# Deformable convolution, softmax and linear attention, and mixture-of-experts layers on images

A Trainium2 kernel in raw Bass, and a series of changes to it. Each change is traced through the code, then its result is given.

Each engine runs its own program in one block and loops four times over two images, one for each slot. SP loads an image into `xc[s]`; PE does the convolution, the attention products and the expert products; ACT and DVE empty PSUM and do the softmax, norm and gating work; Pool computes the reciprocal square roots; ACT stores the result from `xo`, which is the same buffer as `qT`. PSUM is used as five banks or bank pairs, "0", "1", "2", "3a" and "3b": PE takes one through `claim`, which waits on a `free` semaphore, and the reader gives it back through `released` or by adding to that semaphore itself. All other handovers are counted on named semaphores that are never reset, with cumulative targets, most of them from `at` (two slots per iteration) and `at4` (four instances per iteration). DVE adds a few increments to some semaphores before its loop, so that the first waits on them pass.

## The inputs

The reference program's inputs, by name, type and shape:

~~~text
x: float32 [8, 128, 32, 32]
L0_conv_offset_w: float32 [18, 128, 3, 3]
L0_conv_offset_b: float32 [18]
L0_conv_weight: float32 [128, 128, 3, 3]
L0_conv_bias: float32 [128]
L1_conv_Wq: float32 [16, 128]
L1_conv_bq: float32 [16]
L1_conv_Wk: float32 [16, 128]
L1_conv_bk: float32 [16]
L1_conv_Wv: float32 [128, 128]
L1_conv_bv: float32 [128]
L1_conv_Wo: float32 [128, 128]
L1_conv_bo: float32 [128]
L2_attn_Wq: float32 [128, 128]
L2_attn_bq: float32 [128]
L2_attn_Wk: float32 [128, 128]
L2_attn_bk: float32 [128]
L2_attn_Wv: float32 [128, 128]
L2_attn_bv: float32 [128]
L2_ffn_gate_w: float32 [128, 8]
L2_ffn_gate_b: float32 [8]
L2_ffn_W1: float32 [8, 128, 256]
L2_ffn_b1: float32 [8, 256]
L2_ffn_W2: float32 [8, 256, 128]
L2_ffn_b2: float32 [8, 128]
L3_attn_W_qkv: float32 [384, 128]
L3_attn_b_qkv: float32 [384]
L3_attn_kln_w: float32 [16, 1, 8]
L3_attn_kln_b: float32 [16, 1, 8]
L3_attn_vln_w: float32 [16, 1, 8]
L3_attn_vln_b: float32 [16, 1, 8]
L3_attn_W_proj: float32 [128, 128]
L3_attn_b_proj: float32 [128]
L3_ffn_gate_w: float32 [128, 8]
L3_ffn_gate_b: float32 [8]
L3_ffn_W1: float32 [8, 128, 256]
L3_ffn_b1: float32 [8, 256]
L3_ffn_W2: float32 [8, 256, 128]
L3_ffn_b2: float32 [8, 128]
~~~

## The kernel

This version passes the check below. Parts that the changes do not touch are left out, as marked.

~~~python
from contextlib import ExitStack
import concourse.bass as bass
from concourse import mybir
F32 = mybir.dt.float32
BF16 = mybir.dt.bfloat16
ALU = mybir.AluOpType
ACT = mybir.ActivationFunctionType
AX = mybir.AxisListType
P = 128
B = 8
HW = 32
N = HW * HW
NT = N // P
C = 128
TAPS = 9
NOFF = 2 * TAPS
D1 = C // 8
E = 8
HID = 256
HC = HID // P
HEADC = 8
SLOTS = 2
ROWS = P // HW
GN_EPS, LN_EPS, HEAD_EPS = 1e-5, 1e-5, 1e-5
TOEP = N + (NT - 1) * P
LIMIT = 384
def near_pieces():
    return [(c, max(0, P * (c - 1)), min(N, P * (c + 2))) for c in range(NT)]
def far_pieces():
    out = []
    for c, lo, hi in near_pieces():
        for a, b in ((0, lo), (hi, N)):
            while a < b:
                out.append((c, a, min(b, a + LIMIT)))
                a += LIMIT
    return out
PASSES = [near_pieces(), far_pieces()]
PIECES = TAPS * sum(len(p) for p in PASSES)
RING = 4
def layout():
    early = dict(ident=(P, P), grp=(P, P), kvmask=(P, P), base=(NOFF, N), yneg=(P, NT), xneg=(P, 1),
                 offw=(C, TAPS * NOFF), offb=(NOFF, 1), w0=(C, TAPS * C), b0=(C, 1),
                 wq1=(C, D1), wk1=(C, D1), bq1=(D1, 1), bk1=(D1, 1), wv1=(C, C), bv1=(P, C), wo1=(C, C), bo1=(P, C))
    late = dict(wq2=(C, C), wk2=(C, C), bq2=(C, 1), bk2=(C, 1), wv2=(C, C), bv2=(P, C), toep=(P, TOEP),
                low=(P, E * E),
                wq3=(C, C), bq3=(C, 1), wkv3=(C, 2 * C), bkv3=(P, 2 * C), lnw3=(P, 2 * C), lnb3=(P, 2 * C),
                wp3=(C, C), bp3=(P, C))
    for f in "ab":
        late.update({"gw" + f: (C, E), "gb" + f: (P, E), "w1" + f: (C, E * HID), "b1" + f: (P, E * HC),
                     "w2" + f: (P, E * HC * C), "b2" + f: (NT * E, NT * C)})
    return early, late
def columns(part):
    at, out = 0, {}
    for name, (p, n) in part.items():
        out[name] = (at, p, n)
        at += n
    return out, at
def build(nc, x, sel_in, early_in, late_in, out):
# ... lines 59 to 61 left out
    with ExitStack() as ctx:
        def sb(name, shape, dt=F32):
            return ctx.enter_context(nc.sbuf_tensor(name, shape, dt))
        sems = {}
        def sem(name):
            if name not in sems:
                sems[name] = ctx.enter_context(nc.semaphore(name))
            return sems[name]
        early_sb, late_sb = sb("early_sb", [P, en]), sb("late_sb", [P, ln])
        def const(name):
            tile, cols = (early_sb, ecols) if name in ecols else (late_sb, lcols)
            at, p, n = cols[name]
            return tile[0:p, at:at + n]
# ... lines 75 to 94 left out
        pos, rest = prob[0:NOFF, 0:N], prob[0:NOFF, N:2 * N]
        dist = sb("dist", [P, 2 * RING * LIMIT])
        ay = [dist[:, r * LIMIT:(r + 1) * LIMIT] for r in range(RING)]
        hat = [dist[:, (RING + r) * LIMIT:(RING + r + 1) * LIMIT] for r in range(RING)]
        prT = [dist[:, r * N:(r + 1) * N].rearrange("p (a b) -> p a b", a=NT) for r in range(2)]
        mhalf = sb("mhalf", [P, NT])
# ... lines 101 to 112 left out
        cw = [sb(f"cw{s}", [P, NT, E]) for s in range(SLOTS)]
        cwT = [sb(f"cwT{s}", [NT * E, P]) for s in range(SLOTS)]
        wins, ties = (prob[:, r * NT * E * E:(r + 1) * NT * E * E].rearrange("p (a b c) -> p a b c", a=NT, b=E)
                      for r in range(2))
        bqs = sb("bqs", [P, 1])
        hm = [sb(f"hm{s}", [P, NT * 32]) for s in range(SLOTS)]
        kvm = [sb(f"kvm{s}", [P, P]) for s in range(SLOTS)]
        xo = qT
        pair = [ctx.enter_context(nc.psum_tensor(f"pair{i}", [P, N], F32)) for i in range(4)]
        BANKS = ("0", "1", "2", "3a", "3b")
        p3 = {"3a": pair[3][:, 0:512], "3b": pair[3][:, 512:1024]}
        def released(ins, bank):
            return ins.then_inc(sem("free" + bank), 1)
        def at(i, s, k, c):
            return i * (SLOTS * k) + (s * k + c)
        def at4(i, inst, k, c):
            return i * (4 * k) + (inst * k + c)
        UNITS = E * HC
        block = ctx.enter_context(nc.Block())
        @block.sync
        def _(sp):
            sp.dma_start(early_sb[:, :], early_in).then_inc(sem("early_loaded"), 16)
            sp.dma_start(sel[:, :], sel_in).then_inc(sem("early_loaded"), 16)
            with sp.Fori(0, B // SLOTS) as i:
                for s in range(SLOTS):
                    sp.wait_ge(sem(f"x_used{s}"), i)
                    sp.dma_start(xc[s][:, :], x[i * SLOTS + s].rearrange("c h w -> c (h w)")).then_inc(sem(f"x_loaded{s}"), 16)
        @block.gpsimd
        def _(pool):
            pool.memset(mhalf[:, :], -0.5).then_inc(sem("mhalf_set"), 1)
            pool.memset(xpad[:, :, :], 0.0)
            pool.drain().then_inc(sem("pads_zero"), 1)
            pool.wait_ge(sem("mhalf_set"), 1)
            def rsqrt(i, s, which, width):
                pool.wait_ge(sem(which + "_var"), at(i, s, 1, 1))
                pool.tensor_tensor(rstd[s][:, 0:width], var[s][:, 0:width], mhalf[:, 0:width],
                                   ALU.pow).then_inc(sem(which + "_rstd"), 1)
            with pool.Fori(0, B // SLOTS) as i:
                for which, width in (("gn0", 1), ("gn1", 1), ("ln2", NT), ("lnf2", NT), ("ln3", NT), ("lnf3", NT)):
                    for s in range(SLOTS):
                        rsqrt(i, s, which, width)
                        if which == "ln3":
                            pool.wait_ge(sem("ln3_tn"), at(i, s, 1, 1))
                            pool.tensor_tensor(tok[s][:, :, :], tok[s][:, :, :], tn[s][:, :, :],
                                               ALU.add).then_inc(sem("tok3_res"), 1)
        @block.tensor
        def _(pe):
            uses = dict.fromkeys(BANKS, 0)
            totals = {"0": 60, "1": 92, "2": 108, "3a": 70, "3b": 60}
            def claim(i, bank):
                pe.wait_ge(sem("free" + bank), i * totals[bank] + uses[bank])
                uses[bank] += 1
            def gn(i, s, which):
                for c in range(2):
                    pe.wait_ge(sem(which + "_stat"), at(i, s, 2, c + 1))
                    claim(i, "3a")
                    pe.matmul(p3["3a"][:, 0:1], grp, gst[s][:, c:c + 1], start=True, stop=True)\
                        .then_inc(sem(which + "_group"), 1)
            def l0(i, s):
                pe.wait_ge(sem("xpad_set"), at(i, s, 1, 1))
                claim(i, "2")
                for h in range(2):
                    for k in range(TAPS):
                        ky, kx = divmod(k, 3)
                        last = pe.matmul(pair[2][0:NOFF, h * 512:h * 512 + 512], const("offw")[:, k * NOFF:(k + 1) * NOFF],
                                         xpad[:, ky + 16 * h:ky + 16 * h + 16, kx:kx + HW],
                                         start=(k == 0), stop=(k == TAPS - 1))
                last.then_inc(sem("off_ready"), 1)
                for g in range(3 * NT):
                    c, third = divmod(g, 3)
                    bank = ("3a", "3b")[g % 2]
                    claim(i, bank)
                    pe.matmul(p3[bank][:, 0:384], xn[s][:, c * P:(c + 1) * P],
                              const("w0")[:, third * 384:(third + 1) * 384], start=True, stop=True)\
                        .then_inc(sem("z_ready"), 1)
                pe.wait_ge(sem("offs_split"), at(i, s, 3, 3))
                def spread(k):
                    for bank, r in ((1, 2 * k + 1), (2, 2 * k)):
                        claim(i, str(bank))
                        for h in range(2):
                            last = pe.matmul(pair[bank][:, h * 512:(h + 1) * 512], sel[:, r * P:(r + 1) * P],
                                             offs[:, h * 512:(h + 1) * 512], start=True, stop=True)
                        last.then_inc(sem("spread"), 1)
# ... lines 196 to 201 left out
                for m, (p, k) in enumerate(order):
                    for q, (c, lo, hi) in enumerate(PASSES[p]):
                        if q == len(PASSES[p]) - 2 * RING and m + 1 < len(order):
                            spread(order[m + 1][1])
                        pe.wait_ge(sem("hat_ready"), at(i, s, PIECES, n + 1) + RING)
                        for a, b in ((lo, min(hi, 512)), (max(lo, 512), hi)):
                            if a < b:
                                bank = a // 512
                                last = pe.matmul(pair[0][:, a:b], z[:, c, k, :], hat[n % RING][:, a - lo:b - lo],
                                                 start=bank not in opened, stop=m == len(order) - 1,
                                                 skip_group_check=True)
                                opened.add(bank)
                        last.then_inc(sem("hat_used"), 1)
                        n += 1
            def project(i, s, bank, w, src, m, done):
                claim(i, str(bank))
                for h in range(2):
                    last = pe.matmul(pair[bank][0:m, h * 512:(h + 1) * 512], w, src[:, h * 512:(h + 1) * 512],
                                     start=True, stop=True)
                last.then_inc(sem(done), 1)
            def tiles(i, s, bank, src, w, done):
                claim(i, str(bank))
                for j in range(NT):
                    last = pe.matmul(pair[bank][:, j * P:(j + 1) * P], src[:, j * P:(j + 1) * P], w, start=True, stop=True)
                last.then_inc(sem(done), 1)
            def transposes(i, s, bank, src, done):
                claim(i, str(bank))
                for j in range(NT):
                    last = pe.transpose(pair[bank][:, j * P:(j + 1) * P], src[:, j, :], ident)
                last.then_inc(sem(done), 1)
            def core(i, s, inst, rows):
                for j in range(NT + 2):
                    if j < NT:
                        bank = j % 2
                        claim(i, str(bank))
                        for h in range(2):
                            last = pe.matmul(pair[bank][:, h * 512:(h + 1) * 512], qT[s][0:rows, j * P:(j + 1) * P],
                                             kT[s][0:rows, h * 512:(h + 1) * 512], start=True, stop=True)
                        last.then_inc(sem("energy"), 1)
                    if 1 <= j <= NT:
                        jj = j - 1
                        if inst < 2:
                            pe.wait_ge(sem("prob_exp"), at4(i, inst, NT, jj + 1))
                        else:
                            pe.wait_ge(sem("prob_biased"), at(i, s, NT, jj + 1))
                        transposes(i, s, 2, pr[jj % 2].rearrange("p (a b) -> p a b", a=NT), "prob_T")
                    if j >= 2:
                        jj = j - 2
                        bank = ("3a", "3b")[jj % 2]
                        pe.wait_ge(sem("probT_kept"), at4(i, inst, NT, jj + 1))
                        claim(i, bank)
                        for m in range(NT):
                            last = pe.matmul(p3[bank][:, 0:P], prT[jj % 2][:, m, :], vt[s][:, m, :],
                                             start=(m == 0), stop=(m == NT - 1))
                        last.then_inc(sem("pv"), 1)
            def l1(i, s):
                pe.wait_ge(sem("gn1_xn"), at(i, s, 1, 1))
                project(i, s, 0, const("wq1"), xn[s], D1, "proj1")
                project(i, s, 1, const("wk1"), xn[s], D1, "proj1")
                tiles(i, s, 2, xn[s], const("wv1"), "proj1")
                pe.wait_ge(sem("qk1_kept"), at(i, s, 2, 2))
                pe.wait_ge(sem("v1_kept"), at(i, s, 1, 1))
                core(i, s, s, D1)
            def l1_out(i, s):
                pe.wait_ge(sem("o_kept"), at4(i, s, NT, NT))
                transposes(i, s, 2, tn[s], "att1_T")
                pe.wait_ge(sem("y1_kept"), at(i, s, 1, 1))
                claim(i, "0")
                for j in range(NT):
                    pe.matmul(pair[0][:, j * P:(j + 1) * P], xn[s][:, j * P:(j + 1) * P], const("wo1"), start=True, stop=False)
                    last = pe.matmul(pair[0][:, j * P:(j + 1) * P], xc[s][:, j * P:(j + 1) * P], ident, start=False, stop=True)
                last.then_inc(sem("tok1"), 1)
            def ln_T(i, s, which):
                pe.wait_ge(sem(which + "_tn"), at(i, s, 1, 1))
                transposes(i, s, 2, tn[s], which + "_T")
                pe.wait_ge(sem(which + "_tnT"), at(i, s, 1, 1))
            def l2(i, s):
                ln_T(i, s, "ln2")
                project(i, s, 0, const("wq2"), tnT[s], C, "proj2")
                project(i, s, 1, const("wk2"), tnT[s], C, "proj2")
                tiles(i, s, 2, tnT[s], const("wv2"), "proj2")
                pe.wait_ge(sem("qk2_kept"), at(i, s, 2, 2))
                pe.wait_ge(sem("v2_kept"), at(i, s, 1, 1))
                core(i, s, 2 + s, C)
            def ffn(i, s, inst, which, f):
                ln_T(i, s, which)
                claim(i, "3a")
                for j in range(NT):
                    last = pe.matmul(p3["3a"][:, j * E:(j + 1) * E], tnT[s][:, j * P:(j + 1) * P], const("gw" + f),
                                     start=True, stop=True)
                last.then_inc(sem("gate"), 1)
                def hidden(e):
                    for h in range(HC):
                        col = e * HID + h * P
                        project(i, s, (HC * e + h) % 2, const("w1" + f)[:, col:col + P], tnT[s], P, "hidden")
                def pair_claim(q):
                    if q % 2:
                        claim(i, "3a")
                        claim(i, "3b")
                    else:
                        claim(i, "2")
                    return pair[2 + q % 2]
                def back(e, q):
                    pe.wait_ge(sem("gelu"), at4(i, inst, UNITS, HC * (e + 1)))
                    dst = pair_claim(q)
                    for j in range(NT):
                        for h in range(HC):
                            w = (e * HC + h) * C
                            last = pe.matmul(dst[:, j * P:(j + 1) * P], hid[(HC * e + h) % 4][:, j * P:(j + 1) * P],
                                             const("w2" + f)[:, w:w + C], start=(h == 0), stop=(h == HC - 1))
                    last.then_inc(sem("expert"), 1)
                hidden(0)
                hidden(1)
                pe.wait_ge(sem("cw"), at4(i, inst, 1, 1))
                claim(i, "3b")
                pe.matmul(p3["3b"][0:NT * E, 0:P], cw[s][:, :, :].rearrange("p a b -> p (a b)"), ident, start=True, stop=True)\
                    .then_inc(sem("cw_T"), 1)
                back(0, 0)
                hidden(2)
                pe.wait_ge(sem("cwT_kept"), at4(i, inst, 1, 1))
                dst = pair_claim(1)
                for j in range(NT):
                    last = pe.matmul(dst[:, j * P:(j + 1) * P], cwT[s][:, :], const("b2" + f)[:, j * C:(j + 1) * C],
                                     start=True, stop=True)
                last.then_inc(sem("bias2"), 1)
                for e in range(1, E):
                    back(e, e + 1)
                    if e + 2 < E:
                        hidden(e + 2)
            def l3(i, s):
                ln_T(i, s, "ln3")
                project(i, s, 0, const("wq3"), tnT[s], C, "q3")
                for g in range(2):
                    claim(i, str(1 + g))
                    for j in range(4):
                        t0 = (4 * g + j) * P
                        last = pe.matmul(pair[1 + g][:, j * 256:(j + 1) * 256], tnT[s][:, t0:t0 + P], const("wkv3"),
                                         start=True, stop=True)
                    last.then_inc(sem("kv3"), 1)
            def l3_out(i, s):
                kvs = kv[s].rearrange("p (a b) -> p a b", a=NT)
                pe.wait_ge(sem("kv3_normed"), at(i, s, 1, 1))
                claim(i, "3a")
                for j in range(NT):
                    last = pe.matmul(p3["3a"][:, 0:P], kvs[:, j, 0:C], kvs[:, j, C:2 * C], start=(j == 0), stop=(j == NT - 1))
                last.then_inc(sem("state3"), 1)
                pe.wait_ge(sem("state3_kept"), at(i, s, 1, 1))
                pe.wait_ge(sem("q3_kept"), at(i, s, 1, 1))
                project(i, s, 0, kvm[s][:, :], qT[s], P, "read3")
                pe.wait_ge(sem("ret3_kept"), at(i, s, 1, 1))
                tiles(i, s, 1, kT[s], const("wp3"), "proj3")
            def finish(i, s):
                pe.wait_ge(sem("tok_final"), at(i, s, 1, 1))
                transposes(i, s, 2, tok[s], "final_T")
            pe.wait_ge(sem("early_loaded"), 32)
            with pe.Fori(0, B // SLOTS) as i:
# ... lines 358 to 378 left out
                for s in range(SLOTS):
                    finish(i, s)
            assert uses == totals, uses
        @block.scalar
        def _(act):
            def copy_out(i, s, bank, dst, ready, value, done, **kw):
                act.wait_ge(sem(ready), value)
                src = pair[bank][0:dst.shape[0], :]
                released(act.activation(dst, src, ACT.Identity if kw else ACT.Copy, **kw), str(bank))
                return act.drain().then_inc(sem(done), 1)
            def l0(i, s):
# ... lines 390 to 401 left out
                    act.activation(offs[32 * part:32 * part + NOFF, :], src, ACT.Copy).then_inc(sem("offs_split"), 1)
                n = 0
                m = 0
                for p in range(len(PASSES)):
                    for k in range(TAPS):
                        act.wait_ge(sem("spread"), at(i, s, 4 * TAPS, 2 * m + 1))
                        released(act.activation(hx[m % 2], pair[1][:, :], ACT.Abs, bias=const("xneg")), "1")
                        act.wait_ge(sem("spread"), at(i, s, 4 * TAPS, 2 * m + 2))
                        for c, lo, hi in PASSES[p]:
                            act.wait_ge(sem("hat_ready"), at(i, s, PIECES, n + 1))
                            act.activation(ay[n % RING][:, 0:hi - lo], pair[2][:, lo:hi], ACT.Abs,
                                           bias=const("yneg")[:, c:c + 1]).then_inc(sem("ay_ready"), 1)
                            n += 1
                        act.drain().then_inc(sem("free2"), 1)
                        m += 1
            def core(i, s, inst):
                for j in range(NT + 1):
                    if j < NT:
                        act.wait_ge(sem("nmax"), at4(i, inst, NT, j + 1))
                        act.activation(pr[j % 2], pair[j % 2][:, :], ACT.Exp, bias=nmax[s][:, j:j + 1],
                                       accum_out=rsum[s][:, j:j + 1]).then_inc(sem(f"free{j % 2}"), 1)
                        act.drain().then_inc(sem("prob_exp"), 1)
                    if j >= 1:
                        jj = j - 1
                        act.wait_ge(sem("prob_T"), at4(i, inst, NT, jj + 1))
                        act.wait_ge(sem("pv"), at4(i, inst, NT, jj))
                        released(act.activation(prT[jj % 2].rearrange("p a b -> p (a b)"), pair[2][:, :], ACT.Copy), "2")
                        act.drain().then_inc(sem("probT_kept"), 1)
            def l1(i, s):
                act.wait_ge(sem(f"stored{s}"), 16 * i)
                for n, (dst, bias) in enumerate(((qT, "bq1"), (kT, "bk1"))):
                    copy_out(i, s, n, dst[s][0:D1, :], "proj1", at(i, s, 3, n + 1), "qk1_kept", bias=const(bias))
                core(i, s, s)
            def ln_T(i, s, which):
                copy_out(i, s, 2, tnT[s][:, :], which + "_T", at(i, s, 1, 1), which + "_tnT")
            def l2(i, s):
                ln_T(i, s, "ln2")
                copy_out(i, s, 0, qT[s][:, :], "proj2", at(i, s, 3, 1), "qk2_kept", bias=bqs[:, 0:1], scale=float(C) ** -0.5)
                copy_out(i, s, 1, kT[s][:, :], "proj2", at(i, s, 3, 2), "qk2_kept", bias=const("bk2"))
                core(i, s, 2 + s)
            def ffn(i, s, inst, which, f):
                ln_T(i, s, which)
                def gelu(u):
                    if u % HC == 0:
                        act.wait_ge(sem("expert"), at4(i, inst, E, u // HC))
                    act.wait_ge(sem("hidden"), at4(i, inst, UNITS, u + 1))
                    act.activation(hid[u % 4], pair[u % 2][:, :], ACT.Gelu, bias=const("b1" + f)[:, u:u + 1])\
                        .then_inc(sem(f"free{u % 2}"), 1)
                    act.drain().then_inc(sem("gelu"), 1)
                for u in range(4):
                    gelu(u)
                act.wait_ge(sem("logits"), at4(i, inst, 1, 1))
                act.activation(lg[s][:, :, :], lg[s][:, :, :], ACT.Exp).then_inc(sem("gate_exp"), 1)
                for u in range(4, UNITS):
                    gelu(u)
            def l3(i, s):
                ln_T(i, s, "ln3")
                copy_out(i, s, 0, qT[s][:, :], "q3", at(i, s, 1, 1), "q3_kept", bias=const("bq3"))
            def l3_norm(i, s):
                act.wait_ge(sem("kv3_centred"), at(i, s, 1, 1))
                act.activation(prob[:, :], kv[s], ACT.Square).then_inc(sem("kv3_squared"), 1)
                act.wait_ge(sem("kv3_sumsq"), at(i, s, 1, 1))
                act.activation(hm[s][:, :], hm[s][:, :], ACT.Sqrt, scale=1.0 / (HEADC - 1)).then_inc(sem("kv3_std"), 1)
            def l3_gelu(i, s):
                act.wait_ge(sem("p3_biased"), at(i, s, 1, 1))
                act.activation(tn[s][:, :, :], tn[s][:, :, :], ACT.Gelu).then_inc(sem("p3_gelu"), 1)
            def finish(i, s):
                act.wait_ge(sem("final_T"), at(i, s, 1, 1))
                released(act.activation(xo[s][:, :], pair[2][:, :], ACT.Copy), "2")
                act.drain().then_inc(sem("xo_ready"), 1)
                act.wait_ge(sem("xo_ready"), at(i, s, 1, 1))
                act.dma_start(out[i * SLOTS + s].rearrange("c h w -> c (h w)"), xo[s][:, :]).then_inc(sem(f"stored{s}"), 16)
            act.dma_start(late_sb[:, :], late_in).then_inc(sem("late_loaded"), 16)
            act.wait_ge(sem("early_loaded"), 32)
            act.wait_ge(sem("pads_zero"), 1)
            act.wait_ge(sem("seeded"), 1)
            with act.Fori(0, B // SLOTS) as i:
                for s in range(SLOTS):
                    l0(i, s)
                for s in range(SLOTS):
                    l1(i, s)
                act.wait_ge(sem("late_loaded"), 16)
                act.mul(bqs[:, :], const("bq2"), float(C) ** -0.5)
                act.drain()
                for s in range(SLOTS):
                    l2(i, s)
                for s in range(SLOTS):
                    ffn(i, s, s, "lnf2", "a")
                for s in range(SLOTS):
                    l3(i, s)
                for s in range(SLOTS):
                    l3_norm(i, s)
                for s in range(SLOTS):
                    l3_gelu(i, s)
                for s in range(SLOTS):
                    ffn(i, s, 2 + s, "lnf3", "b")
                for s in range(SLOTS):
                    finish(i, s)
            for s in range(SLOTS):
                act.wait_ge(sem(f"stored{s}"), 16 * B // SLOTS)
        @block.vector
        def _(dve):
            def over_tiles(row, n=NT):
                return row.rearrange("p (a b) -> p a b", a=1).to_broadcast([row.shape[0], n, row.shape[1]])
            def inner(col, n):
                return col.rearrange("p (a b) -> p a b", b=1).to_broadcast([P, col.shape[1], n])
            def gn(i, s, which):
                for h in range(2):
                    dve.bn_stats(bst[s][:, 6 * h:6 * h + 6], xc[s][:, 512 * h:512 * h + 512])
                dve.drain()
                dve.bn_aggr(mv[s][:, 0, :], bst[s][:, 0:12])
                dve.drain()
                dve.tensor_copy(gst[s][:, 0:1], mv[s][:, 0, 0:1]).then_inc(sem(which + "_stat"), 1)
                dve.wait_ge(sem(which + "_group"), at(i, s, 2, 1))
                released(dve.tensor_copy(gst[s][:, 2:3], p3["3a"][:, 0:1]), "3a")
                dve.drain()
                dve.tensor_tensor(gst[s][:, 3:4], mv[s][:, 0, 0:1], gst[s][:, 2:3], ALU.subtract)
                dve.drain()
                dve.scalar_tensor_tensor(gst[s][:, 1:2], gst[s][:, 3:4], gst[s][:, 3:4], mv[s][:, 0, 1:2],
                                         ALU.mult, ALU.add).then_inc(sem(which + "_stat"), 1)
                dve.wait_ge(sem(which + "_group"), at(i, s, 2, 2))
                released(dve.tensor_scalar(var[s][:, 0:1], p3["3a"][:, 0:1], GN_EPS, None, ALU.add), "3a")
                dve.drain().then_inc(sem(which + "_var"), 1)
                dve.wait_ge(sem(which + "_rstd"), at(i, s, 1, 1))
                dve.scalar_tensor_tensor(nmr[s][:, 0:1], gst[s][:, 2:3], -1.0, rstd[s][:, 0:1], ALU.mult, ALU.mult)
                dve.drain()
                dve.tensor_scalar(xn[s][:, :], xc[s][:, :], rstd[s][:, 0:1], nmr[s][:, 0:1], ALU.mult, ALU.add)\
                    .then_inc(sem(which + "_xn"), 1)
            def l0(i, s):
# ... lines 531 to 548 left out
                def cut(n):
                    p, k, c, lo, hi = order[n]
                    dve.wait_ge(sem("ay_ready"), at(i, s, PIECES, n + 1))
                    if n == 0 or order[n - 1][:2] != (p, k):
                        m = p * TAPS + k
                        dve.tensor_scalar(hx[m % 2], hx[m % 2], 1.0, 0.0, ALU.subtract, ALU.min)
                    dve.tensor_scalar(ay[n % RING][:, 0:hi - lo], ay[n % RING][:, 0:hi - lo], 1.0, 0.0, ALU.subtract, ALU.min)
                cut(0)
                for n, (p, k, c, lo, hi) in enumerate(order):
                    if n + 1 < len(order):
                        cut(n + 1)
                    dve.drain()
                    dve.wait_ge(sem("hat_used"), at(i, s, PIECES, n + 1))
                    m = p * TAPS + k
                    dve.tensor_tensor(hat[n % RING][:, 0:hi - lo], ay[n % RING][:, 0:hi - lo], hx[m % 2][:, lo:hi],
                                      ALU.mult).then_inc(sem("hat_ready"), 1)
                dve.wait_ge(sem("hat_used"), at(i, s, PIECES, PIECES) + RING)
                released(dve.scalar_tensor_tensor(xc[s][:, :], pair[0][:, :], const("b0"), xc[s][:, :], ALU.add, ALU.add), "0")
                dve.drain()
            def core(i, s, inst):
                for j in range(NT + 3):
                    if j < NT:
                        dve.wait_ge(sem("energy"), at4(i, inst, NT, j + 1))
                        dve.tensor_reduce(nmax[s][:, j:j + 1], pair[j % 2][:, :], AX.X, ALU.max, negate=True)\
                            .then_inc(sem("nmax"), 1)
                    if inst >= 2 and 1 <= j <= NT:
                        jj = j - 1
                        off = (NT - 1 - jj) * P
                        dve.wait_ge(sem("prob_exp"), at4(i, inst, NT, jj + 1))
                        dve.tensor_tensor_reduce(out=pr[jj % 2], in0=pr[jj % 2], in1=const("toep")[:, off:off + N],
                                                 scale=1.0, scalar=0.0, op0=ALU.mult, op1=ALU.add,
                                                 accum_out=rsum[s][:, jj:jj + 1])
                        dve.drain().then_inc(sem("prob_biased"), 1)
                    if j >= 3:
                        jj = j - 3
                        bank = ("3a", "3b")[jj % 2]
                        dve.wait_ge(sem("pv"), at4(i, inst, NT, jj + 1) + 1)
                        dve.reciprocal(rinv[s][:, jj:jj + 1], rsum[s][:, jj:jj + 1])
                        dve.drain()
                        if inst < 2:
                            ins = dve.tensor_scalar(tn[s][:, jj, :], p3[bank][:, 0:P], rinv[s][:, jj:jj + 1], None, ALU.mult)
                        else:
                            ins = dve.scalar_tensor_tensor(tok[s][:, jj, :], p3[bank][:, 0:P], rinv[s][:, jj:jj + 1],
                                                           tok[s][:, jj, :], ALU.mult, ALU.add)
                        released(ins, bank)
                        dve.drain().then_inc(sem("o_kept"), 1)
            def keep_v(i, s, ready, bias, done):
                dve.wait_ge(sem(ready), at(i, s, 3, 3))
                released(dve.tensor_tensor(vt[s][:, :, :], pair[2][:, :].rearrange("p (a b) -> p a b", a=NT),
                                           over_tiles(const(bias)), ALU.add), "2")
                dve.drain().then_inc(sem(done), 1)
            def l1_out(i, s):
                dve.wait_ge(sem("att1_T"), at(i, s, 1, 1))
                released(dve.tensor_tensor(xn[s][:, :], pair[2][:, :], xn[s][:, :], ALU.add), "2")
                dve.drain().then_inc(sem("y1_kept"), 1)
                dve.wait_ge(sem("tok1"), at(i, s, 1, 1))
                released(dve.tensor_tensor(tok[s][:, :, :], pair[0][:, :].rearrange("p (a b) -> p a b", a=NT),
                                           over_tiles(const("bo1")), ALU.add), "0")
                dve.drain().then_inc(sem(f"x_used{s}"), 1)
            def ln(i, s, which):
                for j in range(NT):
                    dve.bn_stats(bst[s][:, 6 * j:6 * j + 6], tok[s][:, j, :])
# ... lines 611 to 622 left out
            def gate(i, s, inst, f):
                dve.wait_ge(sem("gate"), at4(i, inst, 1, 1))
                released(dve.tensor_tensor(lg[s][:, :, :], p3["3a"][:, 0:NT * E].rearrange("p (a b) -> p a b", a=NT),
                                           over_tiles(const("gb" + f)), ALU.add), "3a")
# ... lines 627 to 629 left out
                dve.tensor_tensor(lg[s][:, :, :], lg[s][:, :, :], inner(gmx[s][:, :], E), ALU.subtract)\
                    .then_inc(sem("logits"), 1)
                dve.wait_ge(sem("gate_exp"), at4(i, inst, 1, 1))
                dve.tensor_reduce(gsum[s][:, :], lg[s][:, :, :], AX.X, ALU.add)
                dve.drain()
# ... lines 635 to 643 left out
                dve.drain()
                dve.tensor_tensor(ties[:, :, :, :], ties[:, :, :, :], lower, ALU.mult)
                dve.drain()
                dve.tensor_tensor(wins[:, :, :, :], wins[:, :, :, :], ties[:, :, :, :], ALU.add)
                dve.drain()
                dve.tensor_reduce(cw[s][:, :, :], wins[:, :, :, :], AX.X, ALU.add)
                dve.drain()
                dve.scalar_tensor_tensor(cw[s][:, :, :], cw[s][:, :, :], 1.5, lg[s][:, :, :], ALU.is_lt, ALU.mult)\
                    .then_inc(sem("cw"), 1)
                dve.wait_ge(sem("cw_T"), at4(i, inst, 1, 1))
                released(dve.tensor_copy(cwT[s][:, :], p3["3b"][0:NT * E, 0:P]), "3b")
                dve.drain().then_inc(sem("cwT_kept"), 1)
            def ffn(i, s, inst, f):
                gate(i, s, inst, f)
                def take(e, q):
                    src = pair[2 + q % 2]
                    for j in range(NT):
                        ins = dve.scalar_tensor_tensor(tok[s][:, j, :], src[:, j * P:(j + 1) * P], cw[s][:, j, e:e + 1],
                                                       tok[s][:, j, :], ALU.mult, ALU.add)
                        if q % 2 and j in (NT // 2 - 1, NT - 1):
                            released(ins, "3a" if j < NT // 2 else "3b")
                    if q % 2 == 0:
                        released(ins, "2")
                    dve.drain()
                for e in range(E):
                    dve.wait_ge(sem("expert"), at4(i, inst, E, e + 1) + 1)
                    take(e, 0 if e == 0 else e + 1)
                    if e == 0:
                        dve.wait_ge(sem("bias2"), at4(i, inst, 1, 1))
                        for h, bank in enumerate(("3a", "3b")):
                            released(dve.tensor_tensor(tok[s][:, 4 * h:4 * h + 4, :],
                                                       p3[bank].rearrange("p (a b) -> p a b", a=4),
                                                       tok[s][:, 4 * h:4 * h + 4, :], ALU.add), bank)
                        dve.drain()
            def l3_norm(i, s):
                kvs = kv[s].rearrange("p (a b) -> p a b", a=NT)
                for g in range(2):
                    dve.wait_ge(sem("kv3"), at(i, s, 2, g + 1))
                    released(dve.tensor_tensor(kvs[:, 4 * g:4 * g + 4, :], pair[1 + g][:, :].rearrange("p (a b) -> p a b", a=4),
                                               over_tiles(const("bkv3"), 4), ALU.add), str(1 + g))
                dve.drain()
                heads = kv[s].rearrange("p (g d) -> p g d", d=HEADC)
                dve.tensor_reduce(hm[s][:, :], heads, AX.X, ALU.add)
                dve.drain()
                dve.tensor_scalar(hm[s][:, :], hm[s][:, :], 1.0 / HEADC, None, ALU.mult)
                dve.drain()
                dve.tensor_tensor(heads, heads, inner(hm[s][:, :], HEADC), ALU.subtract).then_inc(sem("kv3_centred"), 1)
                dve.wait_ge(sem("kv3_squared"), at(i, s, 1, 1))
                dve.tensor_reduce(hm[s][:, :], prob[:, :].rearrange("p (g d) -> p g d", d=HEADC), AX.X, ALU.add)\
                    .then_inc(sem("kv3_sumsq"), 1)
                dve.wait_ge(sem("kv3_std"), at(i, s, 1, 1))
                dve.tensor_scalar(hm[s][:, :], hm[s][:, :], HEAD_EPS, None, ALU.add)
                dve.drain()
                dve.reciprocal(hm[s][:, :], hm[s][:, :])
                dve.drain()
                dve.tensor_tensor(heads, heads, inner(hm[s][:, :], HEADC), ALU.mult)
                dve.drain()
                dve.tensor_tensor(kvs, kvs, over_tiles(const("lnw3")), ALU.mult)
                dve.drain()
                dve.tensor_tensor(kvs, kvs, over_tiles(const("lnb3")), ALU.add).then_inc(sem("kv3_normed"), 1)
            def l3_out(i, s):
                dve.wait_ge(sem("state3"), at(i, s, 1, 1))
                released(dve.tensor_tensor(kvm[s][:, :], p3["3a"][:, 0:P], const("kvmask"), ALU.mult), "3a")
                dve.drain().then_inc(sem("state3_kept"), 1)
                dve.wait_ge(sem("read3"), at(i, s, 1, 1))
                released(dve.tensor_tensor(kT[s][:, :], pair[0][:, :], tnT[s][:, :], ALU.add), "0")
                dve.drain().then_inc(sem("ret3_kept"), 1)
                dve.wait_ge(sem("tok3_res"), at(i, s, 1, 1))
                dve.wait_ge(sem("proj3"), at(i, s, 1, 1))
                released(dve.tensor_tensor(tn[s][:, :, :], pair[1][:, :].rearrange("p (a b) -> p a b", a=NT),
                                           over_tiles(const("bp3")), ALU.add), "1")
                dve.drain().then_inc(sem("p3_biased"), 1)
            def l3_add(i, s):
                dve.wait_ge(sem("p3_gelu"), at(i, s, 1, 1))
                dve.tensor_tensor(tok[s][:, :, :], tok[s][:, :, :], tn[s][:, :, :], ALU.add)
                dve.drain()
            dve.memset(offs[:, :], 0.0)
            for name, n in (("hat_ready", RING), ("hat_used", RING), ("pv", 1), ("expert", 1), ("seeded", 1)):
                dve.drain().then_inc(sem(name), n)
            dve.wait_ge(sem("early_loaded"), 32)
            with dve.Fori(0, B // SLOTS) as i:
                for s in range(SLOTS):
                    dve.wait_ge(sem(f"x_loaded{s}"), i * 16 + 16)
                    gn(i, s, "gn0")
                for s in range(SLOTS):
                    l0(i, s)
                for s in range(SLOTS):
                    gn(i, s, "gn1")
                for s in range(SLOTS):
                    keep_v(i, s, "proj1", "bv1", "v1_kept")
                    core(i, s, s)
                for s in range(SLOTS):
                    l1_out(i, s)
                for s in range(SLOTS):
                    ln(i, s, "ln2")
                dve.wait_ge(sem("late_loaded"), 16)
                for s in range(SLOTS):
                    keep_v(i, s, "proj2", "bv2", "v2_kept")
                    core(i, s, 2 + s)
                    ln(i, s, "lnf2")
                for s in range(SLOTS):
                    ffn(i, s, s, "a")
                    ln(i, s, "ln3")
# ... lines 747 to 756 left out
def packed(part, arrays, np):
    cols, n = columns(part)
    out = np.zeros((P, n), np.float32)
    for name, (at, p, width) in cols.items():
        out[0:p, at:at + width] = arrays[name]
    return out
def kernel(**inputs):
# ... lines 764 to 769 left out
    def rows(v):
        return np.broadcast_to(v.reshape(1, -1), (P, v.size))
# ... lines 772 to 794 left out
    for name, layer in (("a", "L2_ffn_"), ("b", "L3_ffn_")):
# ... lines 796 to 800 left out
        a["w1" + name] = w[layer + "W1"].transpose(1, 0, 2).reshape(C, -1)
        a["b1" + name] = w[layer + "b1"].reshape(E * HC, P).T
        a["w2" + name] = w[layer + "W2"].reshape(E * HC, P, C).transpose(1, 0, 2).reshape(P, -1)
        a["b2" + name] = b2
    early, late = layout()
# ... lines 806 to 811 left out
    args = [nc.dram_tensor(k, v.shape, mybir.dt.from_np(v.dtype), kind="ExternalInput").ap() for k, v in arrays.items()]
    result = nc.dram_tensor("result", (B, C, HW, HW), F32, kind="ExternalOutput").ap()
# ... lines 814 to 817 left out
~~~

## The check

Each version is built for the chip and then run in the instruction-level simulator with its race detector on. The run must end, and the outputs must be finite and agree with the reference within bounds. A version can fail by a data race (a PSUM bank conflict among them), a semaphore race, a deadlock, NaN or inf, wrong values, a read of memory that it has not written, or a refusal by the build. The simulator fills memory that was never written with NaN and refuses most reads of bytes that still belong to an earlier tile.

## Change 1, to the kernel above

~~~diff
--- before.py
+++ after.py
@@ -135,7 +135,7 @@
             sp.dma_start(sel[:, :], sel_in).then_inc(sem("early_loaded"), 16)
             with sp.Fori(0, B // SLOTS) as i:
                 for s in range(SLOTS):
-                    sp.wait_ge(sem(f"x_used{s}"), i)
+                    sp.wait_ge(sem(f"x_used{s}"), i + 1)
                     sp.dma_start(xc[s][:, :], x[i * SLOTS + s].rearrange("c h w -> c (h w)")).then_inc(sem(f"x_loaded{s}"), 16)
         @block.gpsimd
         def _(pool):
@@ -160,8 +160,8 @@
             uses = dict.fromkeys(BANKS, 0)
             totals = {"0": 60, "1": 92, "2": 108, "3a": 70, "3b": 60}
             def claim(i, bank):
+                uses[bank] += 1
                 pe.wait_ge(sem("free" + bank), i * totals[bank] + uses[bank])
-                uses[bank] += 1
             def gn(i, s, which):
                 for c in range(2):
                     pe.wait_ge(sem(which + "_stat"), at(i, s, 2, c + 1))
@@ -424,11 +424,10 @@
                     if j >= 1:
                         jj = j - 1
                         act.wait_ge(sem("prob_T"), at4(i, inst, NT, jj + 1))
-                        act.wait_ge(sem("pv"), at4(i, inst, NT, jj))
+                        act.wait_ge(sem("pv"), at4(i, inst, NT, jj + 1))
                         released(act.activation(prT[jj % 2].rearrange("p a b -> p (a b)"), pair[2][:, :], ACT.Copy), "2")
                         act.drain().then_inc(sem("probT_kept"), 1)
             def l1(i, s):
-                act.wait_ge(sem(f"stored{s}"), 16 * i)
                 for n, (dst, bias) in enumerate(((qT, "bq1"), (kT, "bk1"))):
                     copy_out(i, s, n, dst[s][0:D1, :], "proj1", at(i, s, 3, n + 1), "qk1_kept", bias=const(bias))
                 core(i, s, s)
@@ -497,8 +496,8 @@
                     ffn(i, s, 2 + s, "lnf3", "b")
                 for s in range(SLOTS):
                     finish(i, s)
-            for s in range(SLOTS):
-                act.wait_ge(sem(f"stored{s}"), 16 * B // SLOTS)
+                for s in range(SLOTS):
+                    act.wait_ge(sem(f"stored{s}"), 16 * i + 16)
         @block.vector
         def _(dve):
             def over_tiles(row, n=NT):
@@ -582,7 +581,7 @@
                     if j >= 3:
                         jj = j - 3
                         bank = ("3a", "3b")[jj % 2]
-                        dve.wait_ge(sem("pv"), at4(i, inst, NT, jj + 1) + 1)
+                        dve.wait_ge(sem("pv"), at4(i, inst, NT, jj + 1) + 2)
                         dve.reciprocal(rinv[s][:, jj:jj + 1], rsum[s][:, jj:jj + 1])
                         dve.drain()
                         if inst < 2:
@@ -666,7 +665,7 @@
                         released(ins, "2")
                     dve.drain()
                 for e in range(E):
-                    dve.wait_ge(sem("expert"), at4(i, inst, E, e + 1) + 1)
+                    dve.wait_ge(sem("expert"), at4(i, inst, E, e + 1) + 2)
                     take(e, 0 if e == 0 else e + 1)
                     if e == 0:
                         dve.wait_ge(sem("bias2"), at4(i, inst, 1, 1))
@@ -718,7 +717,8 @@
                 dve.tensor_tensor(tok[s][:, :, :], tok[s][:, :, :], tn[s][:, :, :], ALU.add)
                 dve.drain()
             dve.memset(offs[:, :], 0.0)
-            for name, n in (("hat_ready", RING), ("hat_used", RING), ("pv", 1), ("expert", 1), ("seeded", 1)):
+            for name, n in (("hat_ready", RING), ("hat_used", RING), ("pv", 2), ("expert", 2), ("seeded", 1),
+                            *(("free" + b, 1) for b in BANKS), *((f"x_used{s}", 1) for s in range(SLOTS))):
                 dve.drain().then_inc(sem(name), n)
             dve.wait_ge(sem("early_loaded"), 32)
             with dve.Fori(0, B // SLOTS) as i:
~~~

The change seeds `pv` and `expert` with 2, and each `free` and `x_used` semaphore with 1, raises most of the matching waits, and moves both ACT waits on `stored` to one at the end of each iteration. Two things are to be checked: whether `gelu` writes `hid[u % 4]` only after `back` has read its former contents, and whether each store from `xo` ends before `l1` rewrites `qT`.

ACT writes `hid[u % 4]` and `back` reads `hid[(HC * e + h) % 4]`, so with HC = 2 the former contents of expert e's buffers belong to expert e - 2. `expert` starts at 2 and `gelu` still asks for `at4(i, inst, E, u // HC)`, which counts backs only up to e - 3. The next line, `act.wait_ge(sem("hidden"), at4(i, inst, UNITS, u + 1))`, covers the rest. PE issues `hidden(e + 2)` after `back(e, e + 1)`, `hidden(2)` after `back(0, 0)`, and the next call's `hidden(0)` after `back(7, 8)`. The Trainium skill, "TensorE: Matmul & The Clock Gate", states that matmuls complete in program order, so unit u's increment shows that the read is done.

`xo` is `qT`. After both `finish` calls ACT waits for `16 * i + 16` on each `stored{s}`, the full sum of the i + 1 stores issued for that slot. `l1` of the next iteration stands behind this in ACT's program. At i = 3 the target is 64, which is all four stores.

Verdict: it passes the check.

Result: the version passed the check.

## Change 2, on top of change 1

~~~diff
--- before.py
+++ after.py
@@ -424,7 +424,7 @@
                     if j >= 1:
                         jj = j - 1
                         act.wait_ge(sem("prob_T"), at4(i, inst, NT, jj + 1))
-                        act.wait_ge(sem("pv"), at4(i, inst, NT, jj + 1))
+                        act.wait_ge(sem("pv"), at4(i, inst, NT, jj))
                         released(act.activation(prT[jj % 2].rearrange("p a b -> p (a b)"), pair[2][:, :], ACT.Copy), "2")
                         act.drain().then_inc(sem("probT_kept"), 1)
             def l1(i, s):
@@ -442,7 +442,7 @@
                 ln_T(i, s, which)
                 def gelu(u):
                     if u % HC == 0:
-                        act.wait_ge(sem("expert"), at4(i, inst, E, u // HC))
+                        act.wait_ge(sem("expert"), at4(i, inst, E, u // HC + 1))
                     act.wait_ge(sem("hidden"), at4(i, inst, UNITS, u + 1))
                     act.activation(hid[u % 4], pair[u % 2][:, :], ACT.Gelu, bias=const("b1" + f)[:, u:u + 1])\
                         .then_inc(sem(f"free{u % 2}"), 1)
~~~

The change lowers ACT's wait on `pv` in `core` by one and raises its wait on `expert` in `gelu` by one, with both semaphores still seeded with 2. Two things are to be checked: whether the copy into `prT[jj % 2]` starts only after the PV matmuls of `jj - 2` have read that buffer, and whether `gelu` writes `hid[u % 4]` only after `back` of two experts earlier has read it.

ACT's copy writes `prT[jj % 2]`, which the PV matmuls of jj - 2 read before. With `pv` seeded with 2, the target `at4(i, inst, NT, jj)` is reached after PV groups 0 to jj - 3, so it leaves out jj - 2. The line above it, `act.wait_ge(sem("prob_T"), at4(i, inst, NT, jj + 1))`, waits for the transposes of jj. PE issues those in its pass j = jj + 1 and PV group jj - 2 in pass j = jj. A transpose is a matmul, and matmuls complete in program order, so the read is done. For jj = 0 and 1 the PV readers are groups 6 and 7 of the previous `core` call, if there is one, all issued earlier.

For expert e, `gelu` asks for e + 1 above the instance's base; two are seeded, so `back` of experts 0 to e - 2 has completed. Those backs, or at e = 0 and 1 those of the previous instance up to expert 6 and 7, include the last reader of `hid[u % 4]`. The only `gelu` units that `back` of e - 2 waits on are below 2e, its PSUM banks come from DVE or from ACT's earlier `ln_T` copy, and the `gate_exp` that `cw` needs is issued before unit 4.

Verdict: it passes the check.

Result: the version passed the check.

## Change 3, to the kernel above

~~~diff
--- before.py
+++ after.py
@@ -497,8 +497,8 @@
                     ffn(i, s, 2 + s, "lnf3", "b")
                 for s in range(SLOTS):
                     finish(i, s)
-            for s in range(SLOTS):
-                act.wait_ge(sem(f"stored{s}"), 16 * B // SLOTS)
+                for s in range(SLOTS):
+                    act.wait_ge(sem(f"stored{s}"), 16 * i + 16)
         @block.vector
         def _(dve):
             def over_tiles(row, n=NT):
~~~

The change moves ACT's closing waits on `stored` from after the loop to the end of each iteration, with a target of `16 * i + 16`. Two things are to be checked: whether every increment that the wait counts comes from a store already issued when ACT reaches it, and whether the last iteration's waits still cover every store from `xo` before the kernel ends.

ACT issues every store itself: `finish` ends with a `dma_start` from `xo[s]` that adds 16 to `stored{s}`, once per slot and iteration. Both `finish` calls stand before the new waits in ACT's program. When ACT reaches the waits of iteration i, each slot has i + 1 stores issued, worth `16 * i + 16`, which is exactly the target. A DMA already issued waits on no semaphore, so it needs nothing more from ACT or from any other engine. PE, DVE, Pool and SP can come to stand behind ACT meanwhile, but none of them increments `stored{s}`, so no circle forms.

`act.Fori(0, B // SLOTS)` runs i from 0 to 3. At i = 3 the target is 16 * 3 + 16 = 64, and the removed `16 * B // SLOTS` is also 64. Four stores of 16 sum to 64, so the target is met only when every increment of every store has arrived. Both slots are waited for, so all eight images have landed when ACT's program ends.

Verdict: it passes the check.

Result: the version passed the check.

## Change 4, on top of change 1

~~~diff
--- before.py
+++ after.py
@@ -160,8 +160,8 @@
             uses = dict.fromkeys(BANKS, 0)
             totals = {"0": 60, "1": 92, "2": 108, "3a": 70, "3b": 60}
             def claim(i, bank):
+                pe.wait_ge(sem("free" + bank), i * totals[bank] + uses[bank])
                 uses[bank] += 1
-                pe.wait_ge(sem("free" + bank), i * totals[bank] + uses[bank])
             def gn(i, s, which):
                 for c in range(2):
                     pe.wait_ge(sem(which + "_stat"), at(i, s, 2, c + 1))
@@ -442,7 +442,7 @@
                 ln_T(i, s, which)
                 def gelu(u):
                     if u % HC == 0:
-                        act.wait_ge(sem("expert"), at4(i, inst, E, u // HC))
+                        act.wait_ge(sem("expert"), at4(i, inst, E, u // HC + 1))
                     act.wait_ge(sem("hidden"), at4(i, inst, UNITS, u + 1))
                     act.activation(hid[u % 4], pair[u % 2][:, :], ACT.Gelu, bias=const("b1" + f)[:, u:u + 1])\
                         .then_inc(sem(f"free{u % 2}"), 1)
~~~

The change makes `claim` wait before it increments `uses`, with each `free` semaphore still seeded with 1, and raises the wait on `expert` in `gelu` by one. Two things are to be checked: whether a claimed PSUM bank has been released by the reader of its previous contents before PE writes it, and whether `gelu` writes `hid[u % 4]` only after `back` has read its former contents.

`claim` now waits for a count of earlier claims only, while `free3a` starts at 1. Claim n of a bank, numbered from zero, passes after n - 1 releases, although n readers precede it. In the first iteration `gn0` takes 3a twice for each slot, claims 0 to 3. There the waits on `gn0_stat` make good the shortfall, since each such increment after the first follows DVE's previous read of 3a and a drain.

The first z matmul of `l0` for slot 0 is claim 4 of 3a. It asks for 4, which the seed and three releases supply; `l0`'s wait on `xpad_set` is for slot 0. The fourth release belongs to DVE's `tensor_scalar` that fills `var[s][:, 0:1]` for slot 1. PE may therefore write `p3["3a"][:, 0:384]` while DVE reads column 0 of the same bank. The Trainium skill, "PSUM — Partial Sum Buffer", states that the hardware does not arbitrate this and that such reads return wrong data.

In `gelu`, target e + 1 less the seed of 2 counts backs 0 to e - 2, so `hid` holds.

Verdict: it fails with a data race.

Result: the version failed with a data race.

~~~text
PsumBankConflict: PSUM bank conflict (core 0): PE WRITE(pair3) and the earlier DVE READ(pair3) both use PSUM bank 6, partitions 0-31, and nothing orders them: the earlier instruction is DVE instruction #19 and engine PE is only synchronized with DVE instructions through #18. Two engines may not access one 2048-byte PSUM bank within the same 32-partition quadrant at the same time, reads included and whether or not their bytes overlap (here partitions 0-127 on DVE and 0-127 on PE): the bank is one single-ported RAM per partition and the hardware does not arbitrate. On trn2 the NEFF runs to completion and NRT reports TRAINIUM_NC_ERROR_TYPE_PSUM_COLLISION (NRT_EXEC_COMPLETED_WITH_ERR, code 1004), a colliding read can return corrupted data and a colliding Activation or DVE write is mostly dropped; measured for every pairing of a PE write, an Activation read or write and a DVE read or write in one block, clean across quadrants and across banks. Order the two with a semaphore wait, or put them on different banks. (neuron-cc's scheduler fences such pairs, in a pass concourse does not run; Tile serializes the accesses to each PSUM bank.)
[cut]
~~~

## Change 5, on top of change 1

~~~diff
--- before.py
+++ after.py
@@ -442,7 +442,7 @@
                 ln_T(i, s, which)
                 def gelu(u):
                     if u % HC == 0:
-                        act.wait_ge(sem("expert"), at4(i, inst, E, u // HC))
+                        act.wait_ge(sem("expert"), at4(i, inst, E, u // HC + 1))
                     act.wait_ge(sem("hidden"), at4(i, inst, UNITS, u + 1))
                     act.activation(hid[u % 4], pair[u % 2][:, :], ACT.Gelu, bias=const("b1" + f)[:, u:u + 1])\
                         .then_inc(sem(f"free{u % 2}"), 1)
~~~

The change raises ACT's wait on `expert` in `gelu` by one, where `expert` is seeded with 2. Two things are to be checked: whether every `expert` increment that the wait counts can arrive without a `gelu` that stands behind it, and whether `hid[u % 4]` is written only after `back` of two experts earlier has read it, across the change of `inst` too.

With e = `u // HC`, `gelu` asks for e + 1 above the instance's base, and two of the count are seeded. So e - 1 increments of this instance are needed, from `back` of experts 0 to e - 2. `back` of e - 2 waits on `gelu` for `HC * (e - 1)` units, all below unit 2e, which ACT has issued. Its PSUM banks are released by DVE, whose `take` and bias add wait on `expert` and `bias2` and not on ACT, or for `back(0, 0)` by ACT's copy in `ln_T`, issued before any unit of the call. Before `back(0, 0)` PE also waits on `cw`, which needs `gate_exp`; ACT issues that before unit 4, the first unit to wait for this instance's `back(0, 0)`.

Expert e writes `hid` at 2e and 2e + 1 modulo 4, the buffers of expert e - 2, and the count includes that `back`, since PE completes its matmuls in program order. At e = 0 the count is the base less one, so experts 0 to 6 of the previous instance are read; at e = 1 it is the base, so expert 7 is too. In the first instance the targets 1 and 2 are met by the seed.

Verdict: it passes the check.

Result: the version passed the check.

## Change 6, to the kernel above

~~~diff
--- before.py
+++ after.py
@@ -424,7 +424,7 @@
                     if j >= 1:
                         jj = j - 1
                         act.wait_ge(sem("prob_T"), at4(i, inst, NT, jj + 1))
-                        act.wait_ge(sem("pv"), at4(i, inst, NT, jj))
+                        act.wait_ge(sem("pv"), at4(i, inst, NT, jj + 1))
                         released(act.activation(prT[jj % 2].rearrange("p a b -> p (a b)"), pair[2][:, :], ACT.Copy), "2")
                         act.drain().then_inc(sem("probT_kept"), 1)
             def l1(i, s):
~~~

The change raises ACT's wait on `pv` before the copy into `prT[jj % 2]` by one, with `pv` still seeded with 1. Two things are to be checked: whether PE can issue the PV matmuls of `jj - 1` without anything ACT does after this wait, and whether DVE can release `3a` and `3b` for those matmuls while ACT stands there.

With the seed of 1, the target `at4(i, inst, NT, jj + 1)` needs jj PV groups of this instance, 0 to jj - 1. PE issues group jj - 1 in its pass j = jj + 1, after the energy of jj + 1 and the transposes of jj. That energy needs the bank which Exp of jj - 1 released. The transposes need Exp of jj, for inst 2 and 3 also DVE's `prob_biased`, and bank 2 from the copy of jj - 1. Group jj - 1 needs `probT_kept` of that same copy. ACT has issued Exp up to jj + 1 and copies up to jj - 1 before it stands at this wait, so all of these are met.

Group jj - 1 uses the bank of group jj - 3, since 3a and 3b alternate. DVE reads group jj - 3 in its pass j = jj, behind `energy` of jj and, for inst 2 and 3, `prob_exp` of jj - 1, both already supplied. No line of DVE's `core` waits on `probT_kept`. For jj = 1 and 2 the bank's earlier reader belongs to a call before this `core`. The bank is released while ACT stands.

Verdict: it passes the check.

Result: the version passed the check.

## Change 7, to the kernel above

~~~diff
--- before.py
+++ after.py
@@ -160,8 +160,8 @@
             uses = dict.fromkeys(BANKS, 0)
             totals = {"0": 60, "1": 92, "2": 108, "3a": 70, "3b": 60}
             def claim(i, bank):
+                uses[bank] += 1
                 pe.wait_ge(sem("free" + bank), i * totals[bank] + uses[bank])
-                uses[bank] += 1
             def gn(i, s, which):
                 for c in range(2):
                     pe.wait_ge(sem(which + "_stat"), at(i, s, 2, c + 1))
@@ -718,7 +718,8 @@
                 dve.tensor_tensor(tok[s][:, :, :], tok[s][:, :, :], tn[s][:, :, :], ALU.add)
                 dve.drain()
             dve.memset(offs[:, :], 0.0)
-            for name, n in (("hat_ready", RING), ("hat_used", RING), ("pv", 1), ("expert", 1), ("seeded", 1)):
+            for name, n in (("hat_ready", RING), ("hat_used", RING), ("pv", 2), ("expert", 2), ("seeded", 1),
+                            *(("free" + b, 1) for b in BANKS), *((f"x_used{s}", 1) for s in range(SLOTS))):
                 dve.drain().then_inc(sem(name), n)
             dve.wait_ge(sem("early_loaded"), 32)
             with dve.Fori(0, B // SLOTS) as i:
~~~

The change makes `claim` increment `uses` before it waits, seeds each `free` and `x_used` semaphore with 1, and raises the seeds of `pv` and `expert` to 2. Two things are to be checked: whether DVE's waits on `pv` and `expert` still hold each PSUM read until its matmuls are done, and whether the wait on `x_used` holds each load into `xc` until its previous image has been used.

`pv` starts at 2, but DVE's `core` still waits for `at4(i, inst, NT, jj + 1) + 1`, which is reached after groups 0 to jj - 1. Up to jj = 4 the `energy` wait of pass jj + 3 still covers group jj, because PE issues that energy later. From pass 8 on there is none, so groups 5 to 7 can be read unfinished. With `expert` at 2, `take(0, 0)` can likewise read `pair[2]` before `back(0, 0)` ends. Both are faults, but they lie behind the convolution, and SP meets another first.

`x_used0` starts at 1, and SP still waits for `i`. At i = 1 the target 1 is met by DVE's prologue drain, not by the increment in `l1_out`. SP therefore issues the second load into `xc[0]` with nothing to show that the first has landed. The Trainium skill, "DMA: Bandwidth & Descriptors", states that DMAs on one queue are not ordered in their writes; only the completion semaphore shows it. The two loads race on `xc[0]`, which `gn` and later steps still have to read.

Verdict: it fails with a data race.

Result: the version failed with a data race.

~~~text
RaceCondition: Single-core race (core 0)
WRITE(xc0) without proper synchronization with prior op WRITE(xc0) that updates x_loaded0 to 16, but this WRITE only waited on x_loaded0 >= 0. Both are SDMA packets (numbered per (queue, engine) ring, over the whole run, in the order their producers registered them): prior is packets on HWDGE queue of SP (qSPDynamicHW) engines 0,1,2,3,4,5,6,7,8,9,10,11,12,13,14,15 (#2 on engine 0); current is packets on HWDGE queue of SP (qSPDynamicHW) engines 0,1,2,3,4,5,6,7,8,9,10,11,12,13,14,15 (#4 on engine 0): same ring (engine 0), but no packet from #2 up to (not including) #4 carries DMB or WB, and a bi [cut]
[cut]
~~~
